# A change to a kernel

A Trainium2 kernel in raw Bass. Each change is traced through the code before it is run; then its result is given, and at the end why.

## The inputs

From the reference program:

~~~python
kernel_name = 'mk_dlrm_tower_d1_rec_r8_8f63c8'
~~~

The reference program's inputs, by name, type and shape:

~~~text
r_dense_features: float32 [2048, 128]
ids: int32 [2048, 26]
tbl_0: float32 [1250, 128]
tbl_1: float32 [1000, 128]
tbl_2: float32 [1250, 128]
tbl_3: float32 [12500, 128]
tbl_4: float32 [1250, 128]
tbl_5: float32 [1000, 128]
tbl_6: float32 [125000, 128]
tbl_7: float32 [1000, 128]
tbl_8: float32 [1250, 128]
tbl_9: float32 [1000, 128]
tbl_10: float32 [12500, 128]
tbl_11: float32 [1250, 128]
tbl_12: float32 [1250, 128]
tbl_13: float32 [1250, 128]
tbl_14: float32 [1250, 128]
tbl_15: float32 [1250, 128]
tbl_16: float32 [1250, 128]
tbl_17: float32 [1000, 128]
tbl_18: float32 [1250, 128]
tbl_19: float32 [1250, 128]
tbl_20: float32 [1000, 128]
tbl_21: float32 [1250, 128]
tbl_22: float32 [1000, 128]
tbl_23: float32 [12500, 128]
tbl_24: float32 [1000, 128]
tbl_25: float32 [1000, 128]
W_top1: float32 [607, 512]
b_top1: float32 [512]
W_top2: float32 [512, 256]
b_top2: float32 [256]
W_top3: float32 [256, 1]
~~~

## The kernel

This version passes the check below.

~~~python
from contextlib import ExitStack
import numpy as np
import concourse.bass as bass
from concourse import mybir
F32, F32R, I32 = mybir.dt.float32, mybir.dt.float32r, mybir.dt.int32
ALU = mybir.AluOpType
RELU, ABS = mybir.ActivationFunctionType.Relu, mybir.ActivationFunctionType.Abs
P = 128
BATCH, D, FEATURES = 2048, 128, 26
TILES = BATCH // P
PER_BLOCK = 4
BLOCKS = TILES // PER_BLOCK
LAST = BLOCKS - 1
COLS = PER_BLOCK * P
PER_HALF = 2
HALF_COLS = PER_HALF * P
VECTORS = FEATURES + 1
REACH = (VECTORS - 1) // 2
PAIRS = VECTORS * REACH
H1, H2 = 512, 256
LAYER1, LAYER2 = H1 // P, H2 // P
TABLE_ROWS = [1250, 1000, 1250, 12500, 1250, 1000, 125000, 1000, 1250, 1000, 12500, 1250, 1250, 1250, 1250, 1250, 1250,
              1000, 1250, 1250, 1000, 1250, 1000, 12500, 1000, 1000]
SLOT_FEATURES = [6, 3, 10, 23, 2, 4, 8, 11, 12, 13, 14, 15, 16, 18, 19, 21, 0, 1, 5, 7, 9, 17, 20, 22, 24, 25]
SLOT_VECTORS = [0] + [f + 1 for f in SLOT_FEATURES]
GATHERED = [16, 16, 16, 16]
MOST_GATHERED = max(GATHERED)
IN_BLOCK = [FEATURES - n for n in GATHERED]
BLOCK_OF = [m for m in range(BLOCKS) for _ in range(IN_BLOCK[m])]
LOOKS = len(BLOCK_OF)
FIRST_LOOK = [sum(IN_BLOCK[:m]) for m in range(BLOCKS + 1)]
LOOK_FEATURE = [SLOT_FEATURES[GATHERED[m] + s - FIRST_LOOK[m]] for s, m in enumerate(BLOCK_OF)]
ROWS_K = 125
ROWS_SPRAY = ROWS_K - ROWS_K % 16
CHUNKS = [TABLE_ROWS[f] // ROWS_K for f in LOOK_FEATURE]
TABLE_PLACES = 4
HOT_PLACES = 20
ID_PLACES = 3
LOOK_PLACES = 15
SPLIT_AHEAD = 2
HIGH, LOW = range(2)
GROUPS = [[4, 4, 4, 4] for _ in range(BLOCKS)]
IN_QUAD = 4
QUADS = P // IN_QUAD
ROW_TILES = 3
AT_ONCE = 2
SQUARE = AT_ONCE * VECTORS
HALF_P = P // AT_ONCE
SPAN = P // IN_QUAD
LOADED = VECTORS + SPAN
PER_BANK = 8
FILLS = QUADS // PER_BANK
WRAPPED = VECTORS + REACH
F_PER_K = P // REACH
K_PAIRS = F_PER_K * REACH
K_TILES = 1 + PAIRS // K_PAIRS
PAIR_SLICES = K_TILES - 1
STORES = 2 * IN_QUAD
PAIR_LOADS = PAIR_SLICES * IN_QUAD
WEIGHT_LOADS = 7
SHORT_BANKS, LOOK_BANKS, OUT_BANKS = 3, 2, 2
ROW_COLS = {8: 0, 10: 16}
UNITS = [(m, 0, COLS) for m in range(LAST)] + [(LAST, 0, HALF_COLS), (LAST, HALF_COLS, HALF_COLS + P),
                                               (LAST, HALF_COLS + P, COLS)]
STORED = [(t, PER_HALF) for t in range(0, TILES - PER_HALF, PER_HALF)] + [(TILES - 2, 1), (TILES - 1, 1)]
OUTS = LAYER1 + LAYER2 + 1
FIRST, SECOND, THIRD = range(LAYER1), range(LAYER1, LAYER1 + LAYER2), LAYER1 + LAYER2
HALVES_AFTER = [[6, 5, 5, 4] for _ in range(LAST)]
OUTS_AFTER = [4, 6, 7, 7]
FIRST_MOVES = [8, 8, 8, 8]
PART_PAIRS = [(HIGH, HIGH), (HIGH, LOW), (LOW, HIGH)]
SPLIT_WEIGHTS = 2
SPLIT_BESIDE = 2
ACT_HOTS = [1, 2, 4, 5, 7, 8]
LOOKS_BEFORE_TURN = 4
def group_slots(t, g):
    sizes = GROUPS[t // PER_BLOCK]
    first = sum(sizes[:g])
    return range(first, first + sizes[g])
def n_groups(t):
    return len(GROUPS[t // PER_BLOCK])
def groups_by(t):
    return sum(n_groups(i) for i in range(t + 1))
def evens_by(t):
    return sum((n_groups(i) + 1) // 2 for i in range(t + 1))
def odds_by(t):
    return sum(n_groups(i) // 2 for i in range(t + 1))
def turn_use(t, g):
    return groups_by(t - 1) + t * FILLS + g
def fill_use(t, b):
    return groups_by(t) + t * FILLS + b
def gathered_by(t, g):
    return sum(len(group_slots(i, g)) for i in range(t % ROW_TILES, t + 1, ROW_TILES) if g < n_groups(i))
def halves(s):
    c = CHUNKS[s]
    return [range(c // 2), range(c // 2, c)]
def chunks_before(s):
    return sum(CHUNKS[:s])
HALF_ENDS = [chunks_before(s) + part[-1] + 1 for s in range(LOOKS) for part in halves(s)]
def runs_of(s, h):
    part = halves(s)[h]
    place, n = (chunks_before(s) + part[0]) % HOT_PLACES, len(part)
    first = min(n, HOT_PLACES - place)
    return [run for run in ((part[0], first, place), (part[0] + first, n - first, 0)) if run[1]]
def by_act(half):
    s, h = divmod(half, 2)
    return h == 1 and s in ACT_HOTS
def hots_by_act(half):
    return sum(by_act(i) for i in range(half + 1))
def hots_by_dve(half):
    return half + 1 - hots_by_act(half)
def free_places(half):
    if HALF_ENDS[half] <= HOT_PLACES:
        return 0
    last_read = HALF_ENDS[half] - 1 - HOT_PLACES
    return 1 + next(i for i, end in enumerate(HALF_ENDS) if last_read < end)
def look_steps(half):
    s, h = divmod(half, 2)
    part = list(halves(s)[h])
    return [("look", s, part[:2]), ("look", s, part[2:])]
def out_steps(v):
    return ([("product", v, i, k) for i in FIRST for k in range(K_TILES)]
            + [("product", v, i, k) for i in SECOND for k in range(LAYER1)] + [("third", v)])
def matmuls(step):
    return 2 * len(step[2]) if step[0] == "look" else 2
def merge(looks, outs, spread):
    at = [(spread * (i + 0.5) / len(looks), 0, i) for i in range(len(looks))]
    at += [((i + 0.5) / len(outs), 1, i) for i in range(len(outs))]
    return [(looks, outs)[which][i] for _, which, i in sorted(at)]
def work_after(t):
    m, u = divmod(t, PER_BLOCK)
    if m == LAST:
        half, one, two = out_steps(LAST), out_steps(LAST + 1), out_steps(LAST + 2)
        return [out_steps(LAST - 1)[:12], out_steps(LAST - 1)[12:-1], [],
                half[4:-1] + one[:2] + half[-1:] + one[2:-1] + two[:2] + one[-1:] + two[2:]][u]
    first = 2 * FIRST_LOOK[m + 1] + sum(HALVES_AFTER[m][:u])
    looks = [step for half in range(first, first + HALVES_AFTER[m][u]) for step in look_steps(half)]
    outs = out_steps(m - 1)[sum(OUTS_AFTER[:u]):sum(OUTS_AFTER[:u + 1])] if m > 0 else []
    if u == 0:
        return looks[:2 * SPLIT_BESIDE] + merge(looks[2 * SPLIT_BESIDE:], outs, 1.0)
    return merge(looks, outs, 0.8 if u == PER_BLOCK - 1 else 1.0)
def steps_after(t):
    ahead = [("turn", t + 1, g) for g in range(n_groups(t + 1))] if t + 1 < TILES else []
    m, u = divmod(t, PER_BLOCK)
    if m > 1 and u == 0:
        ahead = out_steps(m - 2)[-1:] + ahead
    if t == TILES - 2:
        ahead = ahead[:-1] + out_steps(LAST - 1)[-1:] + out_steps(LAST)[:4] + ahead[-1:]
    return ahead + work_after(t)
STEPS = [steps_after(t) for t in range(TILES)]
START = [step for half in range(2 * IN_BLOCK[0]) for step in look_steps(half)]
START[4 * LOOKS_BEFORE_TURN:4 * LOOKS_BEFORE_TURN] = [("turn", 0, g) for g in range(n_groups(0))]
def done_in(steps):
    ends = []
    for step in steps:
        if step[0] == "turn":
            ends.append(step)
        elif step[0] == "look" and step[2][-1] == CHUNKS[step[1]] - 1:
            ends.append(("look", step[1]))
        elif step[0] == "third":
            ends.append(("out", step[1], THIRD))
        elif step[0] == "product" and step[3] == (K_TILES if step[2] in FIRST else LAYER1) - 1:
            ends.append(("out", step[1], step[2]))
    return ends
ENDS = [done_in(steps) for steps in STEPS]
def looks_in(t):
    return [end[1] for end in ENDS[t] if end[0] == "look"]
def moves_by(t):
    return sum(len(move_parts(tile)) for tile in range(t + 1))
def move_parts(t):
    m, u = divmod(t, PER_BLOCK)
    wrap = -FIRST_LOOK[m] % LOOK_PLACES
    parts = [(0, FIRST_MOVES[m]), (FIRST_MOVES[m], IN_BLOCK[m])] if u == 0 else [(0, IN_BLOCK[m])]
    cut = []
    for a, b in parts:
        cut += [(a, wrap), (wrap, b)] if a < wrap < b else [(a, b)]
    return cut
def out_number(v, i):
    return v * OUTS + i
def part_of(t):
    h = next(h for h, (first, tiles) in enumerate(STORED) if first <= t < first + tiles)
    return h, t - STORED[h][0]
def unit_parts(v):
    return [h for h, (first, _) in enumerate(STORED) if unit_of(first)[0] == v]
def unit_of(t):
    m, u = divmod(t, PER_BLOCK)
    v = next(v for v, (of, a, b) in enumerate(UNITS) if of == m and a <= u * P < b)
    return v, u - UNITS[v][1] // P
def unit_tiles(v):
    return (UNITS[v][2] - UNITS[v][1]) // P
def pair_rows():
    at = {}
    for a in range(VECTORS):
        for b in range(a + 1, VECTORS):
            at[a, b] = D + len(at)
    rows = []
    for f in range(VECTORS):
        for k in range(1, REACH + 1):
            pair = SLOT_VECTORS[f], SLOT_VECTORS[(f + k) % VECTORS]
            rows.append(at[min(pair), max(pair)])
    return rows
def build(nc, dense, ids, ids_by_feature, tables, W1, b1, W2, b2, W3, y):
    with ExitStack() as ctx:
        def sb(name, shape, dt=F32):
            return ctx.enter_context(nc.sbuf_tensor(name, shape, dt))
        def sem(name):
            return ctx.enter_context(nc.semaphore(name))
        def bank(name):
            return ctx.enter_context(nc.psum_tensor(name, [P, 512], F32))
        all_ids = sb("all_ids", [P, TILES, MOST_GATHERED], I32)
        spread_ids = sb("spread_ids", [P, ID_PLACES, COLS], I32)
        rows = sb("rows", [P, ROW_TILES, MOST_GATHERED, D])
        whole_table, low_table, high_table = [], [], []
        for i in range(TABLE_PLACES):
            shape = [P, max(CHUNKS[s] for s in range(i, LOOKS, TABLE_PLACES)), D]
            with nc.sbuf_tensor(f"whole_table{i}", shape, F32) as whole:
                pass
            whole_table.append(whole)
            low_table.append(sb(f"low_table{i}", shape, F32R))
            high_table.append(sb(f"high_table{i}", shape, F32R))
        table_parts = [high_table, low_table]
        one_hot = sb("one_hot", [P, HOT_PLACES, COLS], F32R)
        chunk_row = {c: sb(f"chunk_row{c}", [P, c]) for c in sorted(set(CHUNKS))}
        identity = sb("identity", [P, P])
        ones = sb("ones", [P, 1])
        first_use = sb("first_use", [P, 1])
        looked_up = sb("looked_up", [P, LOOK_PLACES, COLS])
        all_combined = sb("all_combined", [P, P * VECTORS + LOADED - SQUARE])
        combined = all_combined[:, 0:P * VECTORS].rearrange("d (p v) -> d p v", v=VECTORS)
        all_dots = sb("all_dots", [P, SQUARE * PER_HALF * QUADS])
        with nc.sbuf_tensor("dense_cols", [P, 2, COLS], F32) as dense_cols:
            pass
        low_dense = sb("low_dense", [P, 2, COLS], F32R)
        high_dense = sb("high_dense", [P, COLS], F32R)
        with nc.sbuf_tensor("pairs", [P, PAIR_SLICES, COLS], F32) as pairs:
            pass
        low_pairs = sb("low_pairs", [P, PAIR_SLICES, COLS], F32R)
        high_pairs = sb("high_pairs", [P, PAIR_SLICES, COLS], F32R)
        with nc.sbuf_tensor("w1_again", [P, H1], F32) as w1_again:
            pass
        hidden1 = sb("hidden1", [P, LAYER1, COLS])
        hidden2 = sb("hidden2", [P, LAYER2, PER_BLOCK, P])
        with nc.sbuf_tensor("w1", [P, K_TILES, H1], F32) as w1:
            pass
        low_w1 = sb("low_w1", [P, K_TILES, H1], F32R)
        high_w1 = sb("high_w1", [P, K_TILES, H1], F32R)
        w1_parts = [high_w1, low_w1]
        pairs_parts = [high_pairs, low_pairs]
        w2 = sb("w2", [P, LAYER1, H2])
        w3 = sb("w3", [P, LAYER2])
        bias1 = sb("bias1", [P, LAYER1])
        bias2 = sb("bias2", [P, LAYER2])
        y_sb = sb("y_sb", [P, TILES])
        block_scratch = [nc.dram_tensor(f"block_scratch{i}", (P, WRAPPED, PER_HALF * QUADS), F32).ap() for i in range(2)]
        last_scratch = [nc.dram_tensor(f"last_scratch{i}", (P, WRAPPED, STORED[2 * LAST + i][1] * QUADS), F32).ap()
                        for i in range(len(STORED) - 2 * LAST)]
        short_bank = [bank(f"short_bank{i}") for i in range(SHORT_BANKS)]
        row_bank = bank("row_bank")
        look_bank = [bank(f"look_bank{i}") for i in range(LOOK_BANKS)]
        out_bank = [bank(f"out_bank{i}") for i in range(OUT_BANKS)]
        ids_loaded = sem("ids_loaded")
        spread_loaded = [sem(f"spread_loaded{i}") for i in range(ID_PLACES)]
        table_loaded = [sem(f"table_loaded{i}") for i in range(TABLE_PLACES)]
        table_high = sem("table_high")
        table_split = sem("table_split")
        weights_loaded = sem("weights_loaded")
        weights_folded = sem("weights_folded")
        weights_high = sem("weights_high")
        weights_split = sem("weights_split")
        weights_whole = sem("weights_whole")
        inputs_high = sem("inputs_high")
        inputs_split = sem("inputs_split")
        identity_cleared = sem("identity_cleared")
        constants_ready = sem("constants_ready")
        row_bank_ready = sem("row_bank_ready")
        gathered = [[sem(f"gathered{i}_{g}") for g in range(max(len(of) for of in GROUPS))] for i in range(ROW_TILES)]
        dense_loaded = [sem(f"dense_loaded{i}") for i in range(2)]
        one_hot_ready = sem("one_hot_ready")
        act_distances = sem("act_distances")
        act_hot_ready = sem("act_hot_ready")
        ones_ready = sem("ones_ready")
        half_done = sem("half_done")
        look_copied = sem("look_copied")
        look_moved = sem("look_moved")
        turned_done = sem("turned_done")
        even_copied = sem("even_copied")
        odd_copied = sem("odd_copied")
        dense_copied = sem("dense_copied")
        dots_done = sem("dots_done")
        dots_copied = sem("dots_copied")
        out_done = sem("out_done")
        out_copied = sem("out_copied")
        late_copied = sem("late_copied")
        scratch_stored = [sem(f"scratch_stored{i}") for i in range(5)]
        pairs_loaded = [sem(f"pairs_loaded{i}") for i in range(4)]
        y_stored = sem("y_stored")
        block = ctx.enter_context(nc.Block())
        ids_by_tile = ids.rearrange("(p t) f -> p t f", t=TILES)
        def fill_bank(t, b):
            return short_bank[fill_use(t, b) % SHORT_BANKS]
        def turn_bank(t, g):
            return short_bank[turn_use(t, g) % SHORT_BANKS]
        def bank_row(c):
            return row_bank[:, ROW_COLS[c]:ROW_COLS[c] + c]
        def group_views(t, g):
            slots = group_slots(t, g)
            return (combined[:, :, 1 + slots[0]:2 + slots[-1]],
                    turn_bank(t, g)[:, 0:len(slots) * P].rearrange("d (s p) -> d p s", s=len(slots)))
        def landed(t, g):
            return gathered[t % ROW_TILES][g], 16 * gathered_by(t, g)
        def part_stored(h):
            if h < 2 * LAST:
                return scratch_stored[h % 2], STORES * 16 * (h // 2 + 1)
            return scratch_stored[2 + h - 2 * LAST], STORES * 16
        def loaded(v):
            return pairs_loaded[max(0, v - LAST + 1)], PAIR_LOADS * len(unit_parts(v)) * 16 * (v + 1 if v < LAST else 1)
        def copied(n):
            return (out_copied, n + 1) if n < LAST * OUTS else (late_copied, n + 1 - LAST * OUTS)
        def dots_of(h):
            first, tiles = STORED[h]
            at = first % PER_HALF * SQUARE * QUADS
            return all_dots[:, at:at + SQUARE * tiles * QUADS].rearrange("p (c q) -> p c q", c=SQUARE)
        def weight_parts(w):
            return w[:, 0, :], w[0:K_PAIRS, 1:K_TILES, :]
        def input_views(m):
            return [(dense_cols[:, m % 2, :], high_dense[:], low_dense[:, m % 2, :]),
                    (pairs[0:K_PAIRS], high_pairs[0:K_PAIRS], low_pairs[0:K_PAIRS])]
        def scratch_of(h):
            return block_scratch[h % 2] if h < 2 * LAST else last_scratch[h - 2 * LAST]
        def store_dots(h, j):
            to, of = scratch_of(h)[j * SPAN:(j + 1) * SPAN], dots_of(h)
            row, c = j // AT_ONCE * HALF_P + j % AT_ONCE * VECTORS, j % AT_ONCE * VECTORS
            return [(to[:, 1:VECTORS, :], of[row:row + SPAN, c + 1:c + VECTORS, :]),
                    (to[:, VECTORS:WRAPPED, :], of[row:row + SPAN, c:c + REACH, :])]
        def load_pairs(v, h, k, j):
            first, tiles = STORED[h]
            u = first - UNITS[v][0] * PER_BLOCK - UNITS[v][1] // P
            to = pairs[0:K_PAIRS, k, UNITS[v][1]:UNITS[v][2]].rearrange("p (j q) -> p j q", j=IN_QUAD)
            step = WRAPPED + 1
            at = step * F_PER_K * k + 1
            of = scratch_of(h)[j * SPAN:(j + 1) * SPAN].rearrange("f g q -> (f g) q")[at:at + step * F_PER_K]
            of = of.rearrange("(f k) q -> f k q", k=step)[:, 0:REACH]
            return to[:, j, u * QUADS:(u + tiles) * QUADS], of
        def bias_and_place(v, i):
            m, a, b = UNITS[v]
            of = out_bank[out_number(v, i) % OUT_BANKS]
            if i in FIRST:
                return bias1[:, i:i + 1], hidden1[:, i, a:b], of[:, 0:b - a]
            o = i - LAYER1
            return (bias2[:, o:o + 1],
                    hidden2[:, o, a // P:b // P, :].rearrange("h u (i j) -> h j u i", j=IN_QUAD),
                    of[:, 0:b - a].rearrange("h (j u i) -> h j u i", j=IN_QUAD, u=unit_tiles(v)))
        def result_and_place(v):
            m, a, b = UNITS[v]
            return (y_sb[:, m * PER_BLOCK + a // P:m * PER_BLOCK + b // P],
                    out_bank[out_number(v, THIRD) % OUT_BANKS][:, a // P:b // P])
        @block.sync
        def _(sp):
            def load_dense(m):
                if m > 1:
                    sp.wait_ge(out_done, out_number(m - 2, LAYER1))
                    sp.wait_ge(dense_copied, (m - 1) * PER_BLOCK)
                sp.dma_start(dense_cols[:, m % 2, :], dense[:, m * COLS:(m + 1) * COLS]).then_inc(dense_loaded[m % 2], 16)
            def load_ids(s):
                i = s % ID_PLACES
                sp.dma_start(spread_ids[:, i, :], ids_by_feature[s:s + 1, :].to_broadcast([P, COLS])).then_inc(
                    spread_loaded[i], 16)
            def load_table(s):
                i = s % TABLE_PLACES
                t = tables[LOOK_FEATURE[s]].rearrange("(p c) d -> p c d", c=CHUNKS[s])
                for a, b in ((0, ROWS_SPRAY), (ROWS_SPRAY, ROWS_K)):
                    sp.dma_start(whole_table[i][a:b, 0:CHUNKS[s], :], t[a:b]).then_inc(table_loaded[i], 16)
            def load_ahead(s):
                if s + ID_PLACES < LOOKS:
                    sp.wait_ge(one_hot_ready, hots_by_dve(2 * s + 1))
                    if by_act(2 * s + 1):
                        sp.wait_ge(act_hot_ready, hots_by_act(2 * s + 1))
                    load_ids(s + ID_PLACES)
                if s + TABLE_PLACES < LOOKS:
                    sp.wait_ge(half_done, 2 * (s + 1))
                    load_table(s + TABLE_PLACES)
            def load_weights():
                sp.dma_start(w1[:, 0, :], W1[0:D, :]).then_inc(weights_loaded, 16)
                sp.dma_start(w1_again[:], W1[D + PAIRS:D + PAIRS + D, :]).then_inc(weights_loaded, 16)
                sp.dma_start(w1[0:K_PAIRS, 1:K_TILES, :],
                             W1[D:D + PAIRS, :].rearrange("(k p) n -> p k n", p=K_PAIRS)).then_inc(weights_loaded, 16)
                sp.dma_start(w2[:], W2.rearrange("(k p) n -> p k n", p=P)).then_inc(weights_loaded, 16)
                with nc.allow_non_contiguous_dma(reason="a few hundred words of biases, once"):
                    sp.dma_start(w3[:], W3.rearrange("(k p) o -> p (k o)", p=P)).then_inc(weights_loaded, 16)
                    sp.dma_start(bias1[:], b1.rearrange("(k p) -> p k", p=P)).then_inc(weights_loaded, 16)
                    sp.dma_start(bias2[:], b2.rearrange("(k p) -> p k", p=P)).then_inc(weights_loaded, 16)
            def store_part(h, samples):
                sp.wait_ge(dots_copied, sum(STORED[h]) * FILLS)
                if h > 1 and h % 2 == 0 and h < 2 * LAST:
                    sp.wait_ge(*loaded(h // 2 - 1))
                for j in samples:
                    for to, of in store_dots(h, j):
                        sp.dma_start(to, of).then_inc(part_stored(h)[0], 16)
            def load_part(h, samples):
                v = unit_of(STORED[h][0])[0]
                sp.wait_ge(*part_stored(h))
                if v > 0:
                    sp.wait_ge(out_done, out_number(UNITS[v][0] - 1, LAYER1))
                for j in samples:
                    for k in range(PAIR_SLICES):
                        to, of = load_pairs(v, h, k, j)
                        sp.dma_start(to, of).then_inc(loaded(v)[0], 16)
            sp.dma_start(all_ids[:], ids_by_tile).then_inc(ids_loaded, 16)
            for s in range(ID_PLACES):
                load_ids(s)
                load_table(s)
            for s in range(ID_PLACES, TABLE_PLACES):
                load_table(s)
            load_dense(0)
            load_dense(1)
            for s in range(IN_BLOCK[0]):
                load_ahead(s)
            for t in range(TILES):
                m, u = divmod(t, PER_BLOCK)
                looks = looks_in(t)
                last = t == TILES - 1
                ends = [h for h, part in enumerate(STORED) if t + 1 == sum(part)]
                for h in ends:
                    store_part(h, range(IN_QUAD // 2) if last else range(IN_QUAD))
                for h in ends:
                    if h % 2 == 1 or h >= 2 * LAST:
                        load_part(h, range(IN_QUAD // 2) if last else range(IN_QUAD))
                for s in looks:
                    load_ahead(s)
                if u == PER_BLOCK - 2 and m < LAST:
                    load_part(2 * m, range(IN_QUAD))
                if t == 0:
                    load_weights()
                if u == PER_BLOCK - 2 and m > 0 and m + 1 < BLOCKS:
                    load_dense(m + 1)
            sp.wait_ge(*copied(LAST * OUTS - 1))
            sp.wait_ge(*copied(len(UNITS) * OUTS - 1))
            sp.dma_start(y.rearrange("(p t) o -> p (t o)", t=TILES), y_sb[:]).then_inc(y_stored, 16)
            sp.wait_ge(y_stored, 16)
        @block.gpsimd
        def _(pool):
            def gather(t):
                for g in range(n_groups(t)):
                    for slot in group_slots(t, g):
                        nc.gpsimd.indirect_dma_start(
                            rows[:, t % ROW_TILES, slot, :], None, tables[SLOT_FEATURES[slot]][:, :],
                            bass.IndirectOffsetOnAxis(ap=all_ids[:, t, slot:slot + 1], axis=0)).then_inc(gathered[t % ROW_TILES][g], 16)
            nc.gpsimd.memset(ones[:], 1.0).then_inc(ones_ready, 1)
            nc.gpsimd.memset(identity[:], 0.0).then_inc(identity_cleared, 1)
            nc.gpsimd.memset(all_combined[:, P * VECTORS:], 0.0).then_inc(constants_ready, 1)
            for c in chunk_row:
                nc.gpsimd.iota(chunk_row[c][:], pattern=[[1, c]], base=0, channel_multiplier=c,
                               allow_small_or_imprecise_dtypes=True).then_inc(constants_ready, 1)
            pool.wait_ge(identity_cleared, 1)
            nc.gpsimd.affine_select(out=identity[:], in_=identity[:], compare_op=ALU.not_equal, fill=1.0, base=0,
                                    pattern=[[-1, P]], channel_multiplier=1).then_inc(constants_ready, 1)
            pool.wait_ge(ids_loaded, 16)
            for t in range(ROW_TILES):
                gather(t)
            for t in range(ROW_TILES, TILES):
                pool.wait_ge(turned_done, groups_by(t - ROW_TILES))
                gather(t)
        @block.tensor
        def _(pe):
            def look_up(s, chunks):
                c_all = CHUNKS[s]
                if chunks[0] == 0:
                    if s >= LOOK_BANKS:
                        pe.wait_ge(look_copied, s - LOOK_BANKS + 1)
                    pe.wait_ge(table_split, s + 1)
                h = int(chunks[0] >= c_all // 2)
                if by_act(2 * s + h):
                    pe.wait_ge(act_hot_ready, hots_by_act(2 * s + h))
                else:
                    pe.wait_ge(one_hot_ready, hots_by_dve(2 * s + h))
                for c in chunks:
                    for part in (HIGH, LOW):
                        last = nc.tensor.matmul(look_bank[s % LOOK_BANKS][:], table_parts[part][s % TABLE_PLACES][0:ROWS_K, c, :],
                                                one_hot[0:ROWS_K, (chunks_before(s) + c) % HOT_PLACES, :],
                                                start=(c == 0 and part == HIGH), stop=(c == c_all - 1 and part == LOW))
                if chunks[-1] in (c_all // 2 - 1, c_all - 1):
                    last.then_inc(half_done, 1)
            def out_use(v, i):
                return out_bank[out_number(v, i) % OUT_BANKS]
            def wait_for_bank(v, i):
                if out_number(v, i) >= OUT_BANKS:
                    pe.wait_ge(*copied(out_number(v, i) - OUT_BANKS))
            def product(v, i, k):
                m, a, b = UNITS[v]
                if k == 0:
                    wait_for_bank(v, i)
                out = out_use(v, i)[:, 0:b - a]
                if i in FIRST:
                    rows_k, last_k = (P if k == 0 else K_PAIRS), K_TILES - 1
                    if m < LAST:
                        if i == 0 and k == 0:
                            pe.wait_ge(weights_split, 1)
                            pe.wait_ge(inputs_split, m + 1)
                        of_parts = ([high_dense[:], low_dense[:, m % 2, :]] if k == 0 else
                                    [of[0:K_PAIRS, k - 1, :] for of in pairs_parts])
                        for weight, of in PART_PAIRS:
                            last = nc.tensor.matmul(out, w1_parts[weight][0:rows_k, k, i * P:(i + 1) * P], of_parts[of],
                                                    start=(k == 0 and weight == of), stop=(k == last_k and weight == LOW))
                    else:
                        if i == 0 and k == 0:
                            pe.wait_ge(weights_whole, 1)
                            pe.wait_ge(dense_loaded[m % 2], (m // 2 + 1) * 16)
                        if i == 0 and k == 1:
                            pe.wait_ge(*loaded(v))
                        of = dense_cols[:, m % 2, a:b] if k == 0 else pairs[0:K_PAIRS, k - 1, a:b]
                        last = nc.tensor.matmul(out, w1[0:rows_k, k, i * P:(i + 1) * P], of, start=(k == 0), stop=(k == last_k))
                else:
                    o, last_k = i - LAYER1, LAYER1 - 1
                    pe.wait_ge(*copied(out_number(v, k)))
                    last = nc.tensor.matmul(out, w2[:, k, o * P:(o + 1) * P], hidden1[:, k, a:b], start=(k == 0),
                                            stop=(k == last_k))
                if k == last_k:
                    last.then_inc(out_done, 1)
            def third(v):
                m, a, b = UNITS[v]
                wait_for_bank(v, THIRD)
                pe.wait_ge(*copied(out_number(v, THIRD) - 1))
                for u in range(a // P, b // P):
                    for k in range(LAYER2):
                        last = nc.tensor.matmul(out_use(v, THIRD)[:, u:u + 1], hidden2[:, k, u, :], w3[:, k:k + 1],
                                                start=(k == 0), stop=(k == LAYER2 - 1))
                last.then_inc(out_done, 1)
            def wait_for_use(n):
                before = n - SHORT_BANKS
                if before < 0:
                    return
                t = next(t for t in range(TILES) if before < fill_use(t, FILLS))
                if before >= fill_use(t, 0):
                    pe.wait_ge(dots_copied, t * FILLS + before - fill_use(t, 0) + 1)
                elif (before - turn_use(t, 0)) % 2 == 0:
                    pe.wait_ge(even_copied, evens_by(t - 1) + (before - turn_use(t, 0)) // 2 + 1)
                else:
                    pe.wait_ge(odd_copied, odds_by(t - 1) + (before - turn_use(t, 0)) // 2 + 1)
            def turn_group(t, g):
                wait_for_use(turn_use(t, g))
                if t == 0 and g == 0:
                    pe.wait_ge(constants_ready, 2 + len(chunk_row))
                pe.wait_ge(*landed(t, g))
                for q, slot in enumerate(group_slots(t, g)):
                    last = nc.tensor.transpose(turn_bank(t, g)[:, q * P:(q + 1) * P], rows[:, t % ROW_TILES, slot, :], identity[:])
                last.then_inc(turned_done, 1)
            def dot_tile(t):
                pe.wait_ge(even_copied, evens_by(t))
                pe.wait_ge(odd_copied, odds_by(t))
                pe.wait_ge(dense_copied, t + 1)
                pe.wait_ge(look_moved, moves_by(t))
                for b in range(FILLS):
                    wait_for_use(fill_use(t, b))
                    for q in range(PER_BANK):
                        for j in range(0, IN_QUAD, AT_ONCE):
                            at = ((b * PER_BANK + q) * IN_QUAD + j) * VECTORS
                            row = j // AT_ONCE * HALF_P
                            last = nc.tensor.matmul(fill_bank(t, b)[row:row + LOADED, q * SQUARE:(q + 1) * SQUARE],
                                                    all_combined[:, at:at + LOADED], all_combined[:, at:at + SQUARE],
                                                    start=True, stop=True)
                    last.then_inc(dots_done, 1)
            def work(steps):
                for kind, *of in steps:
                    if kind == "look":
                        look_up(*of)
                    elif kind == "product":
                        product(*of)
                    elif kind == "third":
                        third(*of)
                    else:
                        turn_group(*of)
            work(START)
            for t in range(TILES):
                dot_tile(t)
                work(STEPS[t])
        @block.scalar
        def _(act):
            def high_part(s):
                if s >= LOOKS:
                    return
                i, c = s % TABLE_PLACES, CHUNKS[s]
                if s >= TABLE_PLACES:
                    act.wait_ge(half_done, 2 * (s - TABLE_PLACES + 1))
                act.wait_ge(table_loaded[i], (s // TABLE_PLACES + 1) * 32)
                nc.scalar.copy(high_table[i][0:ROWS_K, 0:c, :], whole_table[i][0:ROWS_K, 0:c, :]).then_inc(table_high, 1)
            def make_half(half):
                s, h = divmod(half, 2)
                act.wait_ge(spread_loaded[s % ID_PLACES], (s // ID_PLACES + 1) * 16)
                if free_places(half):
                    act.wait_ge(half_done, free_places(half))
                for c in halves(s)[h]:
                    row = chunk_row[CHUNKS[s]][:, c:c + 1]
                    last = nc.scalar.activation(one_hot[:, (chunks_before(s) + c) % HOT_PLACES, :],
                                                spread_ids[:, s % ID_PLACES, :], ABS, bias=row, scale=-1.0)
                last.then_inc(act_distances, 1)
                act.wait_ge(act_distances, hots_by_act(half))
                for c, n, place in runs_of(s, h):
                    hots = one_hot[:, place:place + n, :]
                    last = nc.scalar.activation(hots, hots, RELU, bias=ones[:, 0:1], scale=-1.0)
                last.then_inc(act_hot_ready, 1)
            def copy_look(s):
                if s >= LOOK_PLACES:
                    act.wait_ge(look_moved, moves_by(BLOCK_OF[s - LOOK_PLACES] * PER_BLOCK + PER_BLOCK - 1))
                act.wait_ge(half_done, 2 * (s + 1))
                nc.scalar.copy(looked_up[:, s % LOOK_PLACES, :], look_bank[s % LOOK_BANKS][:]).then_inc(look_copied, 1)
            def wait_for_tile(t):
                if t > 0:
                    act.wait_ge(dots_done, t * FILLS)
            def move_looks(t, first, last):
                m, u = divmod(t, PER_BLOCK)
                for a, b in move_parts(t):
                    if u == 0 and not first <= a < last:
                        continue
                    s = FIRST_LOOK[m] + a
                    act.wait_ge(look_copied, FIRST_LOOK[m] + b)
                    wait_for_tile(t)
                    place = s % LOOK_PLACES
                    nc.scalar.copy(combined[:, :, 1 + GATHERED[m] + a:1 + GATHERED[m] + b],
                                   looked_up[:, place:place + b - a, u * P:(u + 1) * P].rearrange("d n p -> d p n")).then_inc(
                                       look_moved, 1)
            def copy_dense(t):
                m, u = divmod(t, PER_BLOCK)
                v, place = unit_of(t)
                _, a, b = UNITS[v]
                act.wait_ge(dense_loaded[m % 2], (m // 2 + 1) * 16)
                wait_for_tile(t)
                nc.scalar.copy(
                    combined[:, :, 0].rearrange("d (i j) -> d j i", j=IN_QUAD),
                    dense_cols[:, m % 2, a:b].rearrange("d (j u i) -> d u j i", j=IN_QUAD, u=unit_tiles(v))[:, place]).then_inc(
                        dense_copied, 1)
            def copy_group(t, g):
                act.wait_ge(turned_done, groups_by(t - 1) + g + 1)
                wait_for_tile(t)
                to, of = group_views(t, g)
                nc.scalar.copy(to, of).then_inc(odd_copied, 1)
            def copy_dots(t, b):
                h, place = part_of(t)
                if h > 0 and place == 0 and b == 0:
                    act.wait_ge(*part_stored(min(h - 1, 2 * LAST)))
                act.wait_ge(dots_done, t * FILLS + b + 1)
                at = place * QUADS + b * PER_BANK
                nc.scalar.copy(dots_of(h)[:, :, at:at + PER_BANK],
                               fill_bank(t, b)[:, 0:PER_BANK * SQUARE].rearrange("p (q c) -> p c q", q=PER_BANK)).then_inc(
                                   dots_copied, 1)
            def copy_out(v, i):
                if (v, i) == (0, 0):
                    act.wait_ge(weights_loaded, WEIGHT_LOADS * 16)
                act.wait_ge(out_done, out_number(v, i) + 1)
                if i == THIRD:
                    to, of = result_and_place(v)
                    nc.scalar.copy(to, of).then_inc(out_copied, 1)
                else:
                    bias, to, of = bias_and_place(v, i)
                    nc.scalar.activation(to, of, RELU, bias=bias).then_inc(out_copied, 1)
            def high_weights():
                act.wait_ge(weights_folded, 1)
                for to, of in zip(weight_parts(high_w1), weight_parts(w1)):
                    last = nc.scalar.copy(to, of)
                last.then_inc(weights_high, 1)
            def high_inputs(m):
                act.wait_ge(*loaded(m))
                for whole, high, _ in input_views(m):
                    last = nc.scalar.copy(high, whole)
                last.then_inc(inputs_high, 1)
            def copy_ends(ends):
                for kind, *of in ends:
                    if kind == "turn":
                        t, g = of
                        if g == 0 and t > PER_BLOCK and t % PER_BLOCK == 1:
                            high_inputs(t // PER_BLOCK - 1)
                        if g == 0 and t > 0:
                            move_looks(t, 0, FIRST_MOVES[t // PER_BLOCK])
                        if g % 2 == 1:
                            copy_group(t, g)
                    elif kind == "look":
                        s, = of
                        copy_look(s)
                        m = BLOCK_OF[s]
                        if s == FIRST_MOVES[0] - 1:
                            move_looks(0, 0, FIRST_MOVES[0])
                        if s == FIRST_LOOK[m + 1] - 1:
                            move_looks(m * PER_BLOCK, FIRST_MOVES[m], IN_BLOCK[m])
                        high_part(s + SPLIT_AHEAD)
                        if s + SPLIT_AHEAD in ACT_HOTS[1:]:
                            make_half(2 * (s + SPLIT_AHEAD) + 1)
                    elif of[0] < LAST:
                        copy_out(*of)
            act.wait_ge(ones_ready, 1)
            nc.scalar.activation(first_use[:], ones[:], ABS)
            high_part(0)
            act.wait_ge(constants_ready, 2 + len(chunk_row))
            high_part(1)
            make_half(2 * ACT_HOTS[0] + 1)
            start = done_in(START)
            copy_ends(start[:LOOKS_BEFORE_TURN])
            copy_dense(0)
            copy_ends(start[LOOKS_BEFORE_TURN:])
            for t in range(TILES):
                for b in range(FILLS):
                    copy_dots(t, b)
                if t + 1 < TILES:
                    copy_dense(t + 1)
                    copy_ends(ENDS[t])
                if t == SPLIT_WEIGHTS:
                    high_weights()
            v, h = len(UNITS) - 1, len(STORED) - 1
            act.wait_ge(dots_copied, TILES * FILLS)
            for j in range(IN_QUAD // 2, IN_QUAD):
                for to, of in store_dots(h, j):
                    nc.scalar.dma_start(to, of).then_inc(part_stored(h)[0], 16)
            act.wait_ge(*part_stored(h))
            act.wait_ge(out_done, out_number(LAST - 1, LAYER1))
            for j in range(IN_QUAD // 2, IN_QUAD):
                for k in range(PAIR_SLICES):
                    to, of = load_pairs(v, h, k, j)
                    nc.scalar.dma_start(to, of).then_inc(loaded(v)[0], 16)
        @block.vector
        def _(dve):
            def split_table(s):
                i, c = s % TABLE_PLACES, CHUNKS[s]
                dve.wait_ge(table_high, s + 1)
                nc.vector.tensor_tensor(low_table[i][0:ROWS_K, 0:c, :], whole_table[i][0:ROWS_K, 0:c, :],
                                        high_table[i][0:ROWS_K, 0:c, :], ALU.subtract).then_inc(table_split, 1)
            def make_half(half):
                s, h = divmod(half, 2)
                if h == 0:
                    dve.wait_ge(spread_loaded[s % ID_PLACES], (s // ID_PLACES + 1) * 16)
                if free_places(half):
                    dve.wait_ge(half_done, free_places(half))
                for c, n, place in runs_of(s, h):
                    last = nc.vector.tensor_tensor(
                        one_hot[:, place:place + n, :], spread_ids[:, s % ID_PLACES:s % ID_PLACES + 1, :].to_broadcast([P, n, COLS]),
                        bank_row(CHUNKS[s])[:, c:c + n].unsqueeze(2).to_broadcast([P, n, COLS]), ALU.is_equal)
                last.then_inc(one_hot_ready, 1)
                if h == 1 or by_act(half + 1):
                    split_table(s)
            def copy_group(t, g):
                dve.wait_ge(turned_done, groups_by(t - 1) + g + 1)
                if t > 0:
                    dve.wait_ge(dots_done, t * FILLS)
                to, of = group_views(t, g)
                nc.vector.tensor_copy(to, of).then_inc(even_copied, 1)
            def copy_out(v, i):
                dve.wait_ge(out_done, out_number(v, i) + 1)
                if i == THIRD:
                    to, of = result_and_place(v)
                    nc.vector.tensor_copy(to, of).then_inc(late_copied, 1)
                else:
                    bias, to, of = bias_and_place(v, i)
                    nc.vector.tensor_scalar(to, of, bias, 0.0, ALU.add, ALU.max).then_inc(late_copied, 1)
            def fold_weights():
                dve.wait_ge(weights_loaded, WEIGHT_LOADS * 16)
                nc.vector.tensor_tensor(w1[:, 0, :], w1[:, 0, :], w1_again[:], ALU.add).then_inc(weights_folded, 1)
            def low_weights():
                dve.wait_ge(weights_high, 1)
                for to, of, high in zip(weight_parts(low_w1), weight_parts(w1), weight_parts(high_w1)):
                    last = nc.vector.tensor_tensor(to, of, high, ALU.subtract)
                last.then_inc(weights_split, 1)
            def whole_weights():
                dve.wait_ge(out_done, out_number(LAST - 1, LAYER1))
                for to, low, high in zip(weight_parts(w1), weight_parts(low_w1), weight_parts(high_w1)):
                    last = nc.vector.tensor_tensor(to, high, low, ALU.add)
                last.then_inc(weights_whole, 1)
            def low_inputs(m):
                dve.wait_ge(inputs_high, m + 1)
                for whole, high, low in input_views(m):
                    last = nc.vector.tensor_tensor(low, whole, high, ALU.subtract)
                last.then_inc(inputs_split, 1)
            def make(made, count):
                for half in range(made, min(made + count, 2 * LOOKS)):
                    if not by_act(half):
                        make_half(half)
                return min(made + count, 2 * LOOKS)
            dve.wait_ge(constants_ready, 2 + len(chunk_row))
            for c, row in chunk_row.items():
                nc.vector.tensor_copy(bank_row(c), row[:]).then_inc(row_bank_ready, 1)
            dve.wait_ge(row_bank_ready, len(chunk_row))
            made = make(0, 2 * LOOKS_BEFORE_TURN + 2)
            for g in range(0, n_groups(0), 2):
                copy_group(0, g)
            made = make(made, 2 * IN_BLOCK[0] - made + 4)
            for t in range(LAST * PER_BLOCK):
                for g in range(0, n_groups(t + 1), 2):
                    copy_group(t + 1, g)
                if t > 0 and t % PER_BLOCK == 0:
                    low_inputs(t // PER_BLOCK - 1)
                made = make(made, HALVES_AFTER[t // PER_BLOCK][t % PER_BLOCK])
                if t == SPLIT_WEIGHTS - 1:
                    fold_weights()
                if t == SPLIT_WEIGHTS:
                    low_weights()
            for t in range(LAST * PER_BLOCK, TILES):
                if t + 1 < TILES:
                    for g in range(0, n_groups(t + 1), 2):
                        copy_group(t + 1, g)
                if t == LAST * PER_BLOCK:
                    low_inputs(LAST - 1)
                if t == TILES - 3:
                    whole_weights()
                for kind, *of in ENDS[t]:
                    if kind == "out" and of[0] >= LAST:
                        copy_out(*of)
_INS = (['r_dense_features', 'ids'] + [f'tbl_{i}' for i in range(FEATURES)]
        + ['W_top1', 'b_top1', 'W_top2', 'b_top2', 'W_top3'])
def kernel(**inputs):
    import concourse.bacc as bacc
    from concourse.bass_utils import run_bass_kernel_spmd as run
    nc = bacc.Bacc("TRN2", target_bir_lowering=False, num_devices=1, dynamic_dma_scratch_size=8192)
    order = list(range(D)) + pair_rows() + list(range(D + PAIRS, D + PAIRS + D))
    arrays, args = {}, {}
    for name in _INS:
        a = np.asarray(inputs[name])
        if name == 'W_top1':
            a = a[np.array(order)]
        if name == 'ids':
            a = a[:, SLOT_FEATURES[:MOST_GATHERED]]
        if name == 'r_dense_features':
            a = a.reshape(QUADS, IN_QUAD, TILES, D)
            columns = []
            for m, first, last in UNITS:
                t = a[:, :, m * PER_BLOCK + first // P:m * PER_BLOCK + last // P, :]
                columns.append(t.transpose(3, 1, 2, 0).reshape(D, last - first))
            a = np.concatenate(columns, axis=1)
        a = np.ascontiguousarray(a)
        arrays["in_" + name] = a
        args[name] = nc.dram_tensor("in_" + name, a.shape, mybir.dt.from_np(a.dtype), kind="ExternalInput").ap()
    a = np.asarray(inputs['ids']).reshape(P, BLOCKS, PER_BLOCK, FEATURES).transpose(1, 3, 2, 0)
    a = np.ascontiguousarray(a[BLOCK_OF, LOOK_FEATURE].reshape(LOOKS, COLS))
    arrays["in_ids_by_feature"] = a
    by_feature = nc.dram_tensor("in_ids_by_feature", a.shape, mybir.dt.from_np(a.dtype), kind="ExternalInput").ap()
    y = nc.dram_tensor("out_y", (BATCH, 1), F32, kind="ExternalOutput").ap()
    build(nc, args['r_dense_features'], args['ids'], by_feature, [args[f'tbl_{i}'] for i in range(FEATURES)],
          args['W_top1'], args['b_top1'], args['W_top2'], args['b_top2'], args['W_top3'], y)
    return run(nc, [arrays], core_ids=[0]).results[0]["out_y"]
~~~

## The check

Each version is built for the chip and then run in the instruction-level simulator with its race detector on. The run must end, and the outputs must be finite and agree with the reference within bounds. A version can fail by a data race, a semaphore race, a deadlock, NaN or inf, wrong values, a read of memory that it has not written, or a refusal by the build. The simulator fills memory that was never written with NaN and refuses most reads of bytes that still belong to an earlier tile. The race detector takes semaphore waits and drains, with what follows from them, as order. Queue order serves between TensorE's matmuls and transposes, except in the row-tile case below; on another engine it does not order a compute instruction's write after an earlier compute instruction's read, whatever the distance. It also counts as data races, when nothing orders them, two engines on one PSUM bank and 32-partition quadrant, reads included; two matmuls from different row tiles of one tiling mode into one bank and quadrant; and two Pool instructions in which different Q7 cores both read or both write the same 16 partitions, the cores being counted from each operand's start partition. A wait on an engine's compute instruction covers its earlier compute instructions. Most reads of SBUF or PSUM bytes last written under another tensor's name are refused, padding included.

## Change 1, to the kernel above

~~~diff
--- before.py
+++ after.py
@@ -34,8 +34,8 @@
 ROWS_SPRAY = ROWS_K - ROWS_K % 16
 CHUNKS = [TABLE_ROWS[f] // ROWS_K for f in LOOK_FEATURE]
 TABLE_PLACES = 4
-HOT_PLACES = 20
-ID_PLACES = 3
+HOT_PLACES = 18
+ID_PLACES = 5
 LOOK_PLACES = 15
 SPLIT_AHEAD = 2
 HIGH, LOW = range(2)
~~~

### Trace

1. The diff has one hunk with two constants. `HOT_PLACES` 20→18 alters the depth of `one_hot`, `runs_of`, `free_places`, and the matmul and activation indices modulo that depth. `ID_PLACES` 3→5 alters the depth of `spread_ids`, the number of `spread_loaded` semaphores, the place and count arithmetic, `load_ahead`, and the opening loop on `block.sync`.

2. Space. `one_hot` goes from 20·512·4 = 40960 to 36864 bytes per partition. `spread_ids` goes from 3·2048 = 6144 to 10240. The sum is unchanged and two semaphores are added. Nothing grows past the old total.

3. Hot places. Looked-up features per block are 0,1,5,7,9,17,20,22,24,25, so `CHUNKS` is 10 followed by nine 8s. `HALF_ENDS` begins 5,10,14,18,22,26,30,34,38,42,46,50. With 18 places, half 3 ends at 18, so `free_places` is 0 and it occupies places 14..17. Half 4 (end 22) has last_read 3 and waits for 1. Half 5 (26, read 7) waits for 2, half 8 (38, read 19) for 5, half 9 (42, read 23) for 6, and half 11 (50, read 31) for 8. Half 4 wraps: chunks 18..21 go to places 0..3, last read in half 0. `runs_of` uses the same modulus. Every overwrite waits for the matmuls that read the old contents.

4. Could the tighter ring deadlock? ACT makes half 5 after `copy_look(0)`, which waits for `half_done` 2, and needs 2. Half 9 comes after `copy_look(2)` (6) and needs 6. Half 11 comes after `copy_look(3)` (8) and needs 8. Halves 15 and 17 need 12 and 14, and follow waits for 12 and 14. DVE's opening `make(0, 10)` reaches half 8, needing 5, while PE finishes halves 0..7 before `("turn", 0, g)`. No cycle appears here.

5. Id ring. `load_ids(s + ID_PLACES)` in `load_ahead(s)` waits `one_hot_ready` for `2 * s + 1`, and also `act_hot_ready` where ACT made that half. Look s+5 therefore lands in place s%5 only after look s has been consumed. For s = 5, the waiter asks `spread_loaded[0]` for 32: loads 0 and 5. The id arithmetic is consistent.

6. The opening loop on sync also depends on `ID_PLACES`: `for s in range(ID_PLACES): load_ids(s); load_table(s)`, then `for s in range(ID_PLACES, TABLE_PLACES): load_table(s)`. Before, these gave tables 0,1,2 and then 3. Now the first loop runs s = 0..4 and the second, `range(5, 4)`, is empty. `TABLE_PLACES` is still 4.

7. What does s = 4 do? `i = 4 % 4 = 0`, so it writes `whole_table[0][a:b, 0:8, :]`, with (a,b) = (0,112) and (112,125). Trip s = 0 wrote `whole_table[0][a:b, 0:10, :]` over the same partitions. Is there a wait between them? `load_table` contains none. On `block.sync` the `half_done` wait for a table place stands only in `load_ahead`, which starts after this loop. Trips 1 to 3 contain no waits either.

8. Could the shared queue order those writes? The Trainium skill's DMA page says that two DMAs through the same engine or queue are not ordered in their writes; only the completion semaphore is. Chunks 0..7 of place 0 thus receive two unordered writes, table 0 and table 4. ACT's `high_part(0)` and DVE's `split_table(0)` read the same bytes, also with no order against the second load.

9. Semaphore effect: four DMAs now add 64 to `table_loaded[0]` while `high_part(0)` waits for 32. Increments of look 4's load can meet that wait, which is a semaphore race as well. Later `load_ahead(0)` calls `load_table(4)` again, so later counts are 32 too high and ACT's wait for table 4 at 64 can pass early. Values for look 0 could also be wrong.

10. Weighing: the ring of 18 and the five id places hold up. The unguarded `load_table(4)` is certain on every schedule, because no wait precedes its write over the load of table 0. The conflicting writes arise as the startup DMAs run. The semaphore race on `table_loaded[0]` is the nearest rival and wrong values come after. The forecast is a data race on `whole_table0`.

Verdict before the run: it fails with a data race (chance of passing: 2 in 100).

### Result

The version read memory that it had not written, or went out of bounds.

~~~text
RuntimeError: Attempt to read data for sbuf tensor low_table0 (id: 10) accessed memory that's potentially conflicting with
  - whole_table0 (line 216, 
~~~

## Trying a fix

Steps 6 and 7 found the fault: the opening `load_table(4)` rewrites `whole_table0` without a wait. Because `low_table0` shares those bytes, the read that the message refuses is likely look 0's LOW matmul after `split_table(0)`. Its remaining lines are cut. Opening table loads must stop at `TABLE_PLACES`.

~~~diff
--- before.py
+++ after.py
@@ -407,9 +407,9 @@
                         sp.dma_start(to, of).then_inc(loaded(v)[0], 16)
             sp.dma_start(all_ids[:], ids_by_tile).then_inc(ids_loaded, 16)
-            for s in range(ID_PLACES):
+            for s in range(TABLE_PLACES):
                 load_ids(s)
                 load_table(s)
-            for s in range(ID_PLACES, TABLE_PLACES):
-                load_table(s)
+            for s in range(TABLE_PLACES, ID_PLACES):
+                load_ids(s)
             load_dense(0)
             load_dense(1)
~~~

The opening now loads tables 0 to 3 and ids 0 to 4, once each; `load_ahead(0)` loads table 4 behind `half_done` 2, so `table_loaded[0]` counts 32, then 64. The remaining risk is the 18-place ring: half n needs `half_done` n-3. DVE's last half after tile 0 is 29, needing 26, exactly what PE has finished by then. The four-half lead leaves no spare, but closes no cycle, and space is unchanged. Chance of passing: 93 in 100.

The patched version passed the check.

The pass confirms that the opening table loads were the fault and that 18 hot places and five id places run without a race or deadlock in the simulator; the patched version was not run on a chip. It cures the fault, adds no wait and keeps both constants. Which look's matmul was refused remains a guess at left-out lines, marked "likely". The extra counts on `table_loaded[0]` were never reported by themselves.

## Why change 1 failed

The rule that decides the case is the check's: most reads of bytes last written under another tensor's name are refused. `whole_table[i]` is created in a `with ... pass` that frees it at once, and `low_table{i}` follows with the same shape, so both share their bytes. `split_table` turns the whole table into its low part in place, and a later load into that place hands the bytes back to the whole table's name.

In the passing kernel the opening loops loaded tables 0 to 3 only, one for each place, and `load_ahead(0)` loaded table 4 after `half_done` reached 2, when look 0's matmuls were done.

A chip could be harmed too: nothing in the failing code orders the opening load of table 4 after look 0's use of place 0, and the Trainium skill's DMA page says that a completion wait is what orders DMAs. The failing version was not run on a chip.

The trace in hindsight. Steps 6 and 7 found the faulty write, but step 8 followed it only to the other load and to readers of `whole_table[0]`. It said that DVE's `split_table(0)` reads the same bytes and missed that it also writes them as `low_table0`. The trace never visited the allocation `with nc.sbuf_tensor(f"whole_table{i}", shape, F32) as whole: pass` followed by `sb(f"low_table{i}", ...)`. Read beside the check's sentence on another tensor's name, it points to a refusal at a PE read.

Step 10 assumed that the conflicting DMA writes would be reported first, untested against that rule. The race in step 8 and the semaphore race in step 9 follow from the code, but no run shows either being reported. The patched version has neither: its opening loads touch each table place once, with 32 counts. Step 5 gives `2 * s + 1` as the count waited for on `one_hot_ready`. It is the argument of `hots_by_dve`, whose result is the count; the order that step 5 draws from the wait stands. The numbers of steps 2 to 4 and 9 hold on recount, and the pass bears out step 4's finding of no cycle.

To carry over. When a ring depth grows, run each startup loop that uses it for every other ring the loop fills, here `load_table` bounded by `ID_PLACES`. For an extra write, also list the tensors that share its bytes and ask under which name the next reader reads them.
